# A change to a kernel

A Trainium2 kernel in raw Bass. Each change is traced through the code before it is run; then its result is given, and at the end why.

## The inputs

From the reference program:

~~~python
kernel_name = 'mk_adj_preln_d2_adj_r2_6ce142'
_drawn_inputs = setup_inputs
def setup_inputs(seed: int=0):
    np.random.seed(seed)
    _w = jnp.asarray
    def _rec_inputs():
        import jax
        import jax.numpy as jnp
        _gk = jax.random.key(seed)
        x = -0.0002928 + 1 * jax.random.normal(jax.random.fold_in(_gk, 1), (4096, 256), jnp.float32)
        _w = (1.0 + jnp.arange(4096, dtype=jnp.float32)) ** (-0.5)
        _w = _w / _w.mean()
        _pij = jnp.clip(0.000488281 * _w[:, None] * _w[None, :], 0.0, 1.0)
        _a = jax.random.uniform(jax.random.fold_in(_gk, 2), (4096, 4096)) < _pij
        _af = _a.astype(jnp.float32)
        adj = _af
        return (x, adj)
    x, adj = _rec_inputs()
    def _L0_gnn_setup():
        import jax, jax.numpy as jnp
        import numpy as np
        N = 4096
        D_IN = 256
        HEADS = 8
        DPH = 256 // HEADS
        EDGE_P = 0.01
        key = jax.random.key(seed)
        k1, k2, k3 = jax.random.split(key, 3)
        H = jax.random.normal(k1, (N, D_IN), dtype=jnp.float32)
        adj = (jax.random.uniform(k2, (N, N)) < EDGE_P).astype(jnp.float32)
        limit = float(np.sqrt(6.0 / (D_IN + DPH)))
        W = jax.random.uniform(k3, (HEADS, D_IN, DPH), jnp.float32, -limit, limit)
        b = jnp.zeros((HEADS, DPH), jnp.float32)
        return {'H': H, 'adj': adj, 'W': W, 'b': b}
    _L0_gnn_all = _L0_gnn_setup()
    _L0_gnn_in = {k: v for k, v in _L0_gnn_all.items() if k in ('W', 'b')}
    del _L0_gnn_all
    def _L1_gnn_setup():
        import jax, jax.numpy as jnp
        import numpy as np
        N = 4096
        DIN = 256
        DOUT = 256
        key = jax.random.key(seed)
        k1, k2, k3 = jax.random.split(key, 3)
        H_in = jax.random.normal(k1, (N, DIN), dtype=jnp.float32)
        u = jax.random.uniform(k2, (N, N), dtype=jnp.float32)
        upper = (u < 0.005).astype(jnp.float32)
        upper = jnp.triu(upper, k=1)
        A = upper + upper.T
        limit = np.sqrt(6.0 / (DIN + DOUT)).astype(np.float32)
        W = jax.random.uniform(k3, (DIN, DOUT), dtype=jnp.float32, minval=-limit, maxval=limit)
        return {'H_in': H_in, 'A': A, 'W': W}
    _L1_gnn_all = _L1_gnn_setup()
    _L1_gnn_in = {k: v for k, v in _L1_gnn_all.items() if k in ('W',)}
    del _L1_gnn_all
    return {'x': x, 'adj': adj, 'L0_gnn_W': _L0_gnn_in['W'], 'L0_gnn_b': _L0_gnn_in['b'], 'L1_gnn_W': _L1_gnn_in['W']}
def setup_inputs(seed=0):
    import zlib
    import numpy as np
    out = dict(_drawn_inputs(seed))
    spreads = {'L0_gnn_b': (0.0, 0.1)}
    factors = {}
    for name, (base, spread) in spreads.items():
        noise = np.random.default_rng([zlib.crc32(name.encode()), seed]).standard_normal(out[name].shape)
        drawn = base * np.exp(spread * noise) if base else spread * noise
        out[name] = jnp.asarray(drawn.astype(out[name].dtype))
    for name, factor in factors.items():
        out[name] = (out[name] * factor).astype(out[name].dtype)
    return out
~~~

## The kernel

This version passes the check below.

~~~python
from contextlib import ExitStack
import concourse.bass as bass
from concourse import mybir
from concourse.alu_op_type import AluOpType as ALU
DT = mybir.dt
ACT = mybir.ActivationFunctionType
P = 128
N = 4096
D = 256
BLOCKS = N // P
CHUNK = 512
CHUNKS = N // CHUNK
BATCH = CHUNK // P
GROUP_BLOCKS = 2
GROUP = GROUP_BLOCKS * CHUNK
GROUPS = BLOCKS // GROUP_BLOCKS
STAGES = 4
RING = 8
KEPT_FIRST, KEPT_LAST = 1, CHUNKS - 2
KEPT = KEPT_LAST - KEPT_FIRST + 1
ALL0 = CHUNKS * GROUPS
CHECKS0 = KEPT * GROUPS
H_SCALE = 2.0 ** 11
A_UNIT = 2.0 ** -14
S_UNSCALE = 1.0 / (H_SCALE * A_UNIT)
EPS = 1e-5
BYTE_UNIT = 4.0
STEPS0 = (BATCH + 5) + 6 + 1
def position(c, g):
    return 2 * g + c if isinstance(c, int) and c < 2 else c * GROUPS + g
def ring_use(layer, c, g):
    return (2 * layer + (c != 0)) * GROUPS + g
def load_index(layer, c, g):
    if layer == 0:
        return position(c, g)
    return ALL0 + (c != 0) * GROUPS + g
class Chain:
    def __init__(self, engine, sem):
        self.engine, self.sem, self.base, self.count = engine, sem, 0, 0
    def step(self, instruction):
        instruction.then_inc(self.sem, 1)
        self.count += 1
    def settle(self):
        self.engine.wait_ge(self.sem, self.base + self.count)
    def link(self, instruction):
        self.step(instruction)
        self.settle()
def build(nc, x_in, adj_in, w0_in, w1_in, b_in, out):
    with ExitStack() as ctx:
        def sb(name, shape, dt):
            return ctx.enter_context(nc.sbuf_tensor(name, shape, dt))
        def sem(name):
            return ctx.enter_context(nc.semaphore(name))
        kept = sb("kept", [P, KEPT * GROUPS * GROUP], DT.float8e5)
        ring = sb("ring", [P, RING * GROUP], DT.float8e5)
        stage = sb("stage", [P, STAGES, GROUP], DT.float32)
        hsplit = sb("hsplit", [P, BLOCKS, 2, D], DT.float16)
        xs = sb("xs", [P, BLOCKS, D], DT.float32)
        w = sb("w", [P, 2, D], DT.float32)
        st = sb("st", [P, 2, CHUNK], DT.float32)
        bias = sb("bias", [P, D], DT.float32)
        hfull = sb("hfull", [P, 2, BATCH, D], DT.float32)
        bad_out = sb("bad_out", [P, GROUP], DT.uint8)
        bad = sb("bad", [P, ALL0], DT.float32)
        byte_sum = sb("byte_sum", [P, 2, GROUP // 2], DT.uint16)
        edge_sum = sb("edge_sum", [P, 2, CHUNK], DT.bfloat16)
        per_edge = sb("per_edge", [P, 1], DT.bfloat16)
        eye = sb("eye", [P, P], DT.float32)
        eye8 = sb("eye8", [P, P], DT.float8e5)
        bn = sb("bn", [P, BATCH, 6], DT.float32)
        mean_twice = sb("mean_twice", [P, 2, BATCH], DT.float32)
        mean_diff = sb("mean_diff", [P, BATCH], DT.float32)
        m2_sum = sb("m2_sum", [P, BATCH], DT.float32)
        radicand = sb("radicand", [P, 2, CHUNKS, 2 * BATCH], DT.float32)
        root = sb("root", [P, 2, CHUNKS, 2 * BATCH], DT.float32)
        inv = sb("inv", [P, 2, CHUNKS, 2 * BATCH], DT.float32)
        newton = sb("newton", [P, 2 * BATCH], DT.float32)
        norm_scale = sb("norm_scale", [P, 2, BLOCKS], DT.float32)
        norm_bias = sb("norm_bias", [P, 2, BLOCKS], DT.float32)
        ps_s = [[ctx.enter_context(nc.psum_tensor(f"ps_s{a}{q}", [P, CHUNK], DT.float32)) for q in range(2)]
                for a in range(3)]
        ps_w = [ctx.enter_context(nc.psum_tensor(f"ps_w{j}", [P, CHUNK], DT.float32)) for j in range(2)]
        ps_deg = ps_w[0][:, D:D + BATCH]
        kept16 = kept[:].bitcast(DT.uint16)
        kept32 = kept[:].bitcast(DT.uint32)
        ring16 = ring[:].bitcast(DT.uint16)
        ring32 = ring[:].bitcast(DT.uint32)
        eye32 = eye8[:].bitcast(DT.uint32)
        x_loaded = [sem(f"x_loaded{b}") for b in range(CHUNKS)]
        staged = [sem(f"staged{s}") for s in range(STAGES)]
        w_loaded = sem("w_loaded")
        bias_loaded = sem("bias_loaded")
        cast_done = sem("cast_done")
        check_done = sem("check_done")
        deg_added = sem("deg_added")
        edge_sums = sem("edge_sums")
        pe_groups = sem("pe_groups")
        s_evacuated = sem("s_evacuated")
        w_product = sem("w_product")
        w_read = sem("w_read")
        degrees_read = sem("degrees_read")
        radicand_ready = sem("radicand_ready")
        root_ready = sem("root_ready")
        norm_ready = sem("norm_ready")
        h_ready = sem("h_ready")
        split_ready = sem("split_ready")
        biased = sem("biased")
        consts = sem("consts")
        diag_added = sem("diag_added")
        out_ready = sem("out_ready")
        stored = sem("stored")
        dve_step = sem("dve_step")
        block = ctx.enter_context(nc.Block())
        def tile8(c, g):
            if KEPT_FIRST <= c <= KEPT_LAST:
                o = ((c - KEPT_FIRST) * GROUPS + g) * GROUP
                return kept[:, o:o + GROUP]
            s = g % RING
            return ring[:, s * GROUP:(s + 1) * GROUP]
        @block.sync
        def _(sp):
            def load(c, g, n, casts, checks=None):
                s = n % STAGES
                if casts is not None:
                    sp.wait_ge(cast_done, casts)
                if checks is not None:
                    sp.nop(nofuse=True)
                    sp.wait_ge(check_done, checks)
                src = adj_in[c, :, g * GROUP:(g + 1) * GROUP] if isinstance(c, int) else \
                    adj_in[bass.ds(c, 1), :, g * GROUP:(g + 1) * GROUP].rearrange("a p f -> (a p) f")
                sp.dma_start(stage[:, s, :], src).then_inc(staged[s], 16)
            def load_x(b):
                sp.dma_start(xs[:, b * BATCH:(b + 1) * BATCH, :],
                             x_in[:, b * BATCH * D:(b + 1) * BATCH * D].rearrange("p (j d) -> p j d", d=D)
                             ).then_inc(x_loaded[b], 16)
            def load_w(w_in):
                sp.dma_start(w[:], w_in.rearrange("(q p) e -> p q e", p=P)).then_inc(w_loaded, 16)
            def free_of(n):
                before = n - STAGES
                return (None, None) if before < 0 else (before + 1, before // 2 + 1 if before % 2 else None)
            load_x(0)
            for n in range(2 * GROUPS):
                load(n % 2, n // 2, n, *free_of(n))
                if n % 4 == 1 and n // 4 + 1 < CHUNKS:
                    load_x(n // 4 + 1)
                if n == 3:
                    sp.dma_start(bias[:], b_in.partition_broadcast(P)).then_inc(bias_loaded, 16)
                if n == 15:
                    load_w(w0_in)
            for g in range(GROUPS):
                n = 2 * GROUPS + g
                load(2, g, n, *(free_of(n) if g < STAGES else (n - STAGES + 1, GROUPS + g - STAGES + 1)))
            with sp.Fori(3, KEPT_LAST + 1) as c:
                for g in range(GROUPS):
                    load(c, g, g, c * GROUPS + (g - STAGES + 1), (c - 1) * GROUPS + (g - STAGES + 1))
            for g in range(GROUPS):
                n = load_index(0, CHUNKS - 1, g)
                load(CHUNKS - 1, g, n, n - STAGES + 1, min(CHECKS0, CHECKS0 + g - STAGES + 1))
            for c in (0, CHUNKS - 1):
                for g in range(GROUPS):
                    n = load_index(1, c, g)
                    load(c, g, n, n - STAGES + 1, max(CHECKS0, CHECKS0 + n - ALL0 - STAGES + 1))
                    if c == 0 and g == 4:
                        sp.wait_ge(w_product, CHUNKS * BATCH)
                        load_w(w1_in)
        @block.tensor
        def _(pe):
            def w_products(layer, c):
                pe.wait_ge(s_evacuated, layer * (2 * CHUNKS) + 2 * (c + 1))
                pe.wait_ge(w_loaded, layer * 16 + 16)
                def degrees():
                    pe.wait_ge(edge_sums, c + 1)
                    for i in range(BATCH):
                        nc.tensor.matmul(ps_deg[:, i:i + 1], edge_sum[:, c % 2, i * P:(i + 1) * P], per_edge[:],
                                         start=True, stop=True)
                for j in range(BATCH):
                    if j >= 2 or c > 0:
                        pe.wait_ge(w_read, layer * (CHUNKS * BATCH) + (c * BATCH + j - 1))
                    if j == 2:
                        pe.wait_ge(degrees_read, c + 1)
                    if j == 0 and isinstance(layer, int):
                        if layer == 0:
                            degrees()
                    elif j == 0:
                        with pe.If(layer == 0):
                            degrees()
                    for q in range(2):
                        last = nc.tensor.matmul(ps_w[j % 2][:, 0:D], st[:, q, j * P:(j + 1) * P], w[:, q, :],
                                                start=q == 0, stop=q == 1)
                    last.then_inc(w_product, 1)
            def products(layer, c, g):
                if c == 0 and g % 2 == 0:
                    pe.wait_ge(split_ready, layer * CHUNKS + (g // 2 + 1))
                if g // 2 == c:
                    pe.wait_ge(diag_added, layer * (c + 1) + 1)
                pe.wait_ge(cast_done, position(c, g) + 1)
                if not KEPT_FIRST <= c <= KEPT_LAST:
                    again = load_index(1, c, g) - load_index(0, c, g)
                    pe.wait_ge(cast_done, layer * again + (position(c, g) + 1))
                pe.nop(nofuse=True)
                for i in range(GROUP_BLOCKS):
                    m = g * GROUP_BLOCKS + i
                    for q in range(2):
                        for part in range(2):
                            last = nc.tensor.matmul(
                                ps_s[c % 3][q][:], hsplit[:, m, part, q * P:(q + 1) * P],
                                tile8(c, g)[:, i * CHUNK:(i + 1) * CHUNK],
                                start=m == 0 and part == 0, stop=m == BLOCKS - 1 and part == 1)
                last.then_inc(pe_groups, 1)
            pe.wait_ge(consts, 3)
            with pe.Fori(0, 2) as layer:
                for g in range(GROUPS):
                    products(layer, 0, g)
                    if g == 0:
                        with pe.If(layer == 1):
                            w_products(0, CHUNKS - 1)
                    products(layer, 1, g)
                for c in range(2, CHUNKS):
                    for g in range(GROUPS):
                        products(layer, c, g)
                        if c == 2 and g == 1:
                            w_products(layer, 0)
                        if c == 2 and g == 6:
                            w_products(layer, 1)
                        if c > 2 and g == 1:
                            w_products(layer, c - 1)
            w_products(1, CHUNKS - 1)
        @block.scalar
        def _(act):
            act.wait_ge(consts, 2)
            act.activation(eye8[:], eye[:], ACT.Copy, scale=A_UNIT, saturate=False).then_inc(diag_added, 1)
            def cast(layer, c, g):
                n = load_index(layer, c, g)
                act.wait_ge(staged[n % STAGES], 16 * (n // STAGES + 1))
                if not KEPT_FIRST <= c <= KEPT_LAST:
                    u = ring_use(layer, c, g) - RING
                    if u >= 0:
                        ulayer, rest = divmod(u, 2 * GROUPS)
                        uc, ug = (CHUNKS - 1) * (rest // GROUPS), rest % GROUPS
                        act.wait_ge(pe_groups, ulayer * ALL0 + position(uc, ug) + 1)
                        act.wait_ge(deg_added, min(ALL0, ulayer * ALL0 + position(uc, ug) + 1))
                nc.scalar.activation(tile8(c, g), stage[:, n % STAGES, :], ACT.Copy, scale=A_UNIT,
                                     saturate=False).then_inc(cast_done, 1)
            def square_roots(layer, b):
                k = 4 if layer == 0 else 8
                act.wait_ge(radicand_ready, layer * CHUNKS + b + 1)
                nc.scalar.activation(root[:, layer, b, 0:k], radicand[:, layer, b, 0:k], ACT.Sqrt
                                     ).then_inc(root_ready, 1)
            def normalise(layer, b):
                act.wait_ge(norm_ready, layer * CHUNKS + b + 1)
                if layer * CHUNKS + b >= 2:
                    act.wait_ge(split_ready, layer * CHUNKS + b - 1)
                for j in range(BATCH):
                    m = b * BATCH + j
                    last = nc.scalar.activation(hfull[:, b % 2, j, :], xs[:, m, :], ACT.Relu,
                                                bias=norm_bias[:, layer, m:m + 1], scale=norm_scale[:, layer, m:m + 1])
                last.then_inc(h_ready, 1)
            def evacuate(layer, c):
                k = layer * CHUNKS + c
                act.wait_ge(pe_groups, layer * ALL0 + position(c, GROUPS - 1) + 1)
                if k > 0:
                    act.wait_ge(w_product, BATCH * k)
                for q in range(2):
                    nc.scalar.activation(st[:, q, :], ps_s[c % 3][q][:], ACT.Copy, scale=S_UNSCALE
                                         ).then_inc(s_evacuated, 1)
            square_roots(0, 0)
            normalise(0, 0)
            for b in range(CHUNKS):
                cast(0, 0, 2 * b)
                cast(0, 1, 2 * b)
                if b + 1 < CHUNKS:
                    square_roots(0, b + 1)
                cast(0, 0, 2 * b + 1)
                if b + 1 < CHUNKS:
                    normalise(0, b + 1)
                cast(0, 1, 2 * b + 1)
            for g in range(GROUPS):
                cast(0, 2, g)
                if g == 2:
                    evacuate(0, 0)
                if g == 6:
                    evacuate(0, 1)
                if g == 10:
                    square_roots(1, 0)
                if g == 15:
                    square_roots(1, 1)
            for c in range(3, CHUNKS - 1):
                for g in range(GROUPS):
                    cast(0, c, g)
                    if g == 7:
                        evacuate(0, c - 1)
                    if g == 13:
                        square_roots(1, c - 1)
            for g in range(GROUPS):
                cast(0, CHUNKS - 1, g)
                if g == 7:
                    evacuate(0, CHUNKS - 2)
                if g == 9:
                    square_roots(1, CHUNKS - 2)
                if g in (10, 12, 14):
                    normalise(1, (g - 10) // 2)
            for g in range(STAGES):
                cast(1, 0, g)
                if g < 2:
                    normalise(1, 3 + g)
            evacuate(0, CHUNKS - 1)
            normalise(1, 5)
            square_roots(1, CHUNKS - 1)
            cast(1, 0, STAGES)
            normalise(1, 6)
            cast(1, 0, STAGES + 1)
            normalise(1, 7)
            for g in range(STAGES + 2, GROUPS):
                cast(1, 0, g)
            for g in range(RING):
                cast(1, CHUNKS - 1, g)
            for c in range(CHUNKS - 1):
                evacuate(1, c)
            for g in range(RING, GROUPS):
                cast(1, CHUNKS - 1, g)
            evacuate(1, CHUNKS - 1)
        @block.vector
        def _(dve):
            chain = Chain(dve, dve_step)
            def statistics(layer, b):
                turn = b % 2 if layer == 0 else 0
                if layer == 0 and b > 0:
                    dve.wait_ge(radicand_ready, b)
                if layer == 0 and b > 1:
                    dve.wait_ge(norm_ready, b - 1)
                for j in range(BATCH):
                    chain.step(nc.vector.bn_stats(bn[:, j, :], block_of(xs, b * BATCH + j)))
                mean_even, m2_even, mean_odd, m2_odd = (bn[:, :, i] for i in (1, 2, 4, 5))
                chain.settle()
                chain.step(nc.vector.tensor_tensor(mean_twice[:, turn], mean_even, mean_odd, ALU.add))
                chain.step(nc.vector.tensor_tensor(mean_diff[:], mean_even, mean_odd, ALU.subtract))
                chain.step(nc.vector.tensor_tensor(m2_sum[:], m2_even, m2_odd, ALU.add))
                chain.settle()
                chain.step(nc.vector.scalar_tensor_tensor(out=mean_diff[:], in0=mean_diff[:], scalar=0.25,
                                                          in1=mean_diff[:], op0=ALU.mult, op1=ALU.mult))
                chain.step(nc.vector.tensor_scalar(m2_sum[:], m2_sum[:], 1.0 / D, EPS, ALU.mult, ALU.add))
                chain.settle()
                nc.vector.tensor_tensor(part_of(radicand, layer, b, 0, BATCH), m2_sum[:], mean_diff[:], ALU.add
                                        ).then_inc(radicand_ready, 1)
            def block_of(t, m):
                return t[:, m, :] if isinstance(m, int) else t[:, bass.ds(m, 1), :].rearrange("p a d -> p (a d)")
            def part_of(t, layer, b, lo, hi):
                v = t[:, layer]
                return v[:, b, lo:hi] if isinstance(b, int) else \
                    v[:, bass.ds(b, 1), lo:hi].rearrange("p a d -> p (a d)")
            def four_of(t, layer, b):
                v = t[:, layer, :]
                return v[:, b * BATCH:(b + 1) * BATCH] if isinstance(b, int) else v[:, bass.ds(b * BATCH, BATCH)]
            def scales(layer, b, between=()):
                between = list(between)
                def link(instruction):
                    chain.step(instruction)
                    if between:
                        between.pop(0)()
                    chain.settle()
                k = BATCH * (layer + 1)
                rad, iv = part_of(radicand, layer, b, 0, k), part_of(inv, layer, b, 0, k)
                nw = newton[:, 0:k]
                dve.wait_ge(root_ready, b + (layer * CHUNKS + 1))
                link(nc.vector.reciprocal(iv, part_of(root, layer, b, 0, k)))
                link(nc.vector.tensor_tensor(nw, iv, iv, ALU.mult))
                link(nc.vector.tensor_tensor(nw, nw, rad, ALU.mult))
                link(nc.vector.tensor_scalar(nw, nw, -0.5, 1.5, ALU.mult, ALU.add))
                link(nc.vector.tensor_tensor(iv, iv, nw, ALU.mult))
                if layer == 0:
                    link(nc.vector.tensor_scalar(four_of(norm_scale, 0, b), iv, H_SCALE, None, ALU.mult))
                else:
                    link(nc.vector.scalar_tensor_tensor(
                        out=four_of(norm_scale, 1, b), in0=part_of(inv, 1, b, 0, BATCH), scalar=H_SCALE,
                        in1=part_of(inv, 1, b, BATCH, 2 * BATCH), op0=ALU.mult, op1=ALU.mult))
                nc.vector.scalar_tensor_tensor(
                    out=four_of(norm_bias, layer, b), in0=mean_twice[:, b % 2 if layer == 0 else 0], scalar=-0.5,
                    in1=four_of(norm_scale, layer, b), op0=ALU.mult, op1=ALU.mult).then_inc(norm_ready, 1)
                for work in between:
                    work()
            def split(layer, b):
                dve.wait_ge(h_ready, layer * CHUNKS + b + 1)
                if layer == 1:
                    dve.wait_ge(pe_groups, (CHUNKS - 1) * GROUPS + 2 * b + 2)
                high, low = (hsplit[:, b * BATCH:(b + 1) * BATCH, i, :] for i in range(2))
                chain.link(nc.vector.tensor_copy(high, hfull[:, b % 2]))
                nc.vector.tensor_tensor(low, hfull[:, b % 2], high, ALU.subtract).then_inc(split_ready, 1)
            def check(index, n, staged_count):
                s = n % STAGES
                dve.wait_ge(staged[s], staged_count)
                if not (isinstance(index, int) and index == 0):
                    dve.wait_ge(check_done, index)
                column = bad[:, index:index + 1] if isinstance(index, int) else bad[:, bass.ds(index, 1)]
                nc.vector.scalar_tensor_tensor(out=bad_out[:], in0=stage[:, s, :], scalar=1.0, in1=stage[:, s, :],
                                               op0=ALU.is_equal, op1=ALU.not_equal, accum_out=column
                                               ).then_inc(check_done, 1)
            def add_degrees(c, g, turn):
                dve.wait_ge(cast_done, position(c, g) + 1)
                words = GROUP // 2
                if not isinstance(c, int):
                    tile = kept16[:, bass.ds(c * (GROUPS * words) + (g - GROUPS * KEPT_FIRST) * words, words)]
                elif KEPT_FIRST <= c <= KEPT_LAST:
                    tile = kept16[:, ((c - KEPT_FIRST) * GROUPS + g) * words:((c - KEPT_FIRST) * GROUPS + g + 1) * words]
                else:
                    tile = ring16[:, g % RING * words:(g % RING + 1) * words]
                total = byte_sum[:, turn]
                if g == 0:
                    if not (isinstance(c, int) and c < 2):
                        dve.wait_ge(edge_sums, c - 1)
                    nc.vector.tensor_copy(total, tile).then_inc(deg_added, 1)
                else:
                    dve.wait_ge(deg_added, position(c, g) - (isinstance(c, int) and c < 2))
                    nc.vector.tensor_tensor(total, total, tile, ALU.add).then_inc(deg_added, 1)
            def fold_degrees(c, turn):
                half = GROUP // 4
                low, high = byte_sum[:, turn, 0:half], byte_sum[:, turn, half:]
                dve.wait_ge(deg_added, position(c, GROUPS - 1) + 1)
                chain.link(nc.vector.tensor_tensor(low, low, high, ALU.add))
                nc.vector.tensor_copy(edge_sum[:, turn], low.bitcast(DT.uint8)).then_inc(edge_sums, 1)
            def epilogue0(c):
                dve.wait_ge(biased, c + 1)
                dve.wait_ge(w_product, c * BATCH + 1)
                nc.vector.tensor_scalar(part_of(radicand, 1, c, BATCH, 2 * BATCH), ps_deg, 1.0, None, ALU.add
                                        ).then_inc(degrees_read, 1)
                for j in range(BATCH):
                    dve.wait_ge(w_product, c * BATCH + (j + 1))
                    rows = block_of(xs, c * BATCH + j)
                    nc.vector.tensor_tensor(rows, ps_w[j % 2][:, 0:D], rows, ALU.add).then_inc(w_read, 1)
                dve.wait_ge(radicand_ready, c + CHUNKS)
                dve.wait_ge(norm_ready, c + CHUNKS)
                dve.wait_ge(w_read, c * BATCH + BATCH)
                dve.nop(nofuse=True)
                statistics(1, c)
            def epilogue1(c):
                if not (isinstance(c, int) and c == 0):
                    dve.wait_ge(out_ready, c)
                for j in range(BATCH):
                    dve.wait_ge(w_product, c * BATCH + (CHUNKS * BATCH + j + 1))
                    nc.vector.tensor_scalar(hfull[:, 0, j, :], ps_w[j % 2][:, 0:D], part_of(inv, 1, c, BATCH + j, BATCH + j + 1),
                                            0.0, ALU.mult, ALU.max).then_inc(w_read, 1)
                dve.wait_ge(w_read, c * BATCH + (CHUNKS * BATCH + BATCH))
                rows = xs[:, c * BATCH:(c + 1) * BATCH, :] if isinstance(c, int) else xs[:, bass.ds(c * BATCH, BATCH), :]
                nc.vector.tensor_tensor(rows, hfull[:, 0], rows, ALU.add).then_inc(out_ready, 1)
            dve.wait_ge(x_loaded[0], 16)
            statistics(0, 0)
            scales(0, 0)
            for b in range(CHUNKS):
                split(0, b)
                work = []
                for g in (2 * b, 2 * b + 1):
                    n = position(1, g)
                    work.append(lambda g=g, n=n: check(g, n, 16 * (n // STAGES + 1)))
                    work.append(lambda g=g: add_degrees(0, g, 0))
                    work.append(lambda g=g: add_degrees(1, g, 1))
                if b + 1 < CHUNKS:
                    dve.wait_ge(x_loaded[b + 1], 16)
                    statistics(0, b + 1)
                    work.pop(0)()
                    scales(0, b + 1, work[:3])
                    work = work[3:]
                for piece in work:
                    piece()
            fold_degrees(0, 0)
            fold_degrees(1, 1)
            def checked_chunk(c, turn, staged_base):
                for g in range(GROUPS):
                    check((c - 1) * GROUPS + g, g, staged_base + 16 * (g // STAGES + 1))
                    add_degrees(c, g, turn)
                    if isinstance(c, int) and c == 2:
                        if g == 6:
                            epilogue0(0)
                        if g == 9:
                            scales(1, 0)
                    elif g == 3:
                        scales(1, c - 2)
                    if g == 12:
                        epilogue0(c - 1)
                fold_degrees(c, turn)
            checked_chunk(2, 0, 2 * 16 * GROUPS // STAGES)
            before = chain.count
            with dve.Fori(3, KEPT_LAST, 2) as c:
                chain.base, chain.count = (c - 3) * STEPS0 + before, 0
                checked_chunk(c, 1, c * (16 * GROUPS // STAGES))
                checked_chunk(c + 1, 0, (c + 1) * (16 * GROUPS // STAGES))
                assert chain.count == 2 * STEPS0, chain.count
            chain.base, chain.count = 0, before + (KEPT_LAST - 2) * STEPS0
            for g in range(GROUPS):
                add_degrees(CHUNKS - 1, g, 1)
                if g == 1:
                    scales(1, CHUNKS - 3)
                if g == 8:
                    epilogue0(CHUNKS - 2)
                if g == 9:
                    scales(1, CHUNKS - 2)
                if g in (11, 13, 15):
                    split(1, (g - 11) // 2)
            fold_degrees(CHUNKS - 1, 1)
            def check1(c, g):
                n = load_index(1, c, g)
                check(CHECKS0 + n - ALL0, n, 16 * (n // STAGES + 1))
            for g in range(STAGES):
                check1(0, g)
                if g == 1:
                    split(1, 3)
            split(1, 4)
            epilogue0(CHUNKS - 1)
            split(1, 5)
            scales(1, CHUNKS - 1)
            split(1, 6)
            check1(0, STAGES)
            split(1, 7)
            for g in range(STAGES + 1, GROUPS):
                check1(0, g)
            for g in range(8):
                check1(CHUNKS - 1, g)
            epilogue1(0)
            with dve.Fori(1, CHUNKS - 2) as c:
                epilogue1(c)
            for g in range(8, 12):
                check1(CHUNKS - 1, g)
            epilogue1(CHUNKS - 2)
            for g in range(12, GROUPS):
                check1(CHUNKS - 1, g)
            epilogue1(CHUNKS - 1)
        @block.gpsimd
        def _(pool):
            pool.memset(eye[:], 0.0).then_inc(consts, 1)
            pool.wait_ge(consts, 1)
            pool.affine_select(out=eye[:], in_=eye[:], compare_op=ALU.not_equal, fill=1.0, base=0,
                               pattern=[[-1, P]], channel_multiplier=1).then_inc(consts, 1)
            pool.memset(per_edge[:], 1.0 / BYTE_UNIT).then_inc(consts, 1)
            pool.wait_ge(bias_loaded, 16)
            for b in range(CHUNKS):
                rows = xs[:, b * BATCH:(b + 1) * BATCH, :]
                pool.wait_ge(h_ready, b + 1)
                pool.tensor_tensor(rows, rows, bias[:].unsqueeze(1).to_broadcast([P, BATCH, D]), ALU.add
                                   ).then_inc(biased, 1)
            diagonals = BATCH
            step = (CHUNK + P) // 4
            def add_eye(words, base):
                for j in range(diagonals):
                    o = base + j * step
                    d = words[:, o:o + P // 4] if isinstance(o, int) else words[:, bass.ds(o, P // 4)]
                    last = nc.gpsimd.tensor_tensor(d, d, eye32, ALU.add)
                last.then_inc(diag_added, 1)
            pool.wait_ge(diag_added, 1)
            pool.wait_ge(cast_done, ALL0 + 2)
            add_eye(ring32, 0)
            with pool.Fori(KEPT_FIRST, KEPT_LAST + 1) as c:
                tile_words = GROUP // 4
                add_eye(kept32, (c - KEPT_FIRST) * (GROUPS * tile_words) + c * (2 * tile_words))
            for b in range(CHUNKS - 1):
                pool.wait_ge(out_ready, b + 1)
                pool.dma_start(out[:, b * BATCH * D:(b + 1) * BATCH * D],
                               xs[:, b * BATCH:(b + 1) * BATCH, :].rearrange("p j d -> p (j d)")).then_inc(stored, 16)
            pool.wait_ge(cast_done, ALL0 + 2 * GROUPS)
            add_eye(ring32, (GROUPS - 2) % RING * (GROUP // 4))
            b = CHUNKS - 1
            pool.wait_ge(out_ready, b + 1)
            pool.dma_start(out[:, b * BATCH * D:(b + 1) * BATCH * D],
                           xs[:, b * BATCH:(b + 1) * BATCH, :].rearrange("p j d -> p (j d)")).then_inc(stored, 16)
            pool.wait_ge(stored, 16 * CHUNKS)
def kernel(x, adj, L0_gnn_W, L0_gnn_b, L1_gnn_W):
    import numpy as np
    import concourse.bacc as bacc
    from concourse.bass_utils import run_bass_kernel_spmd
    x, adj, w0, b0, w1 = (np.asarray(a) for a in (x, adj, L0_gnn_W, L0_gnn_b, L1_gnn_W))
    arrays = {
        "x_in": np.ascontiguousarray(x.reshape(BLOCKS, P, D).transpose(1, 0, 2)).reshape(P, BLOCKS * D),
        "adj_in": np.ascontiguousarray(adj.reshape(CHUNKS, CHUNK, BLOCKS, P).transpose(0, 3, 2, 1)
                                       ).reshape(CHUNKS, P, BLOCKS * CHUNK),
        "w0_in": np.ascontiguousarray(w0.transpose(1, 0, 2)).reshape(D, D),
        "w1_in": np.ascontiguousarray(w1),
        "b_in": np.ascontiguousarray(b0).reshape(D),
    }
    nc = bacc.Bacc("TRN2", target_bir_lowering=False, num_devices=1)
    ins = [nc.dram_tensor(k, v.shape, DT.float32, kind="ExternalInput").ap() for k, v in arrays.items()]
    out = nc.dram_tensor("out", (P, BLOCKS * D), DT.float32, kind="ExternalOutput").ap()
    build(nc, *ins, out)
    r = run_bass_kernel_spmd(nc, [arrays], core_ids=[0])
    return np.ascontiguousarray(r.results[0]["out"].reshape(P, BLOCKS, D).transpose(1, 0, 2)).reshape(N, D)
~~~

## The check

Each version is built for the chip and then run in the instruction-level simulator with its race detector on. The run must end, and the outputs must be finite and agree with the reference within bounds. A version can fail by a data race, a semaphore race, a deadlock, NaN or inf, wrong values, a read of memory that it has not written, or a refusal by the build. The simulator fills memory that was never written with NaN and refuses most reads of bytes that still belong to an earlier tile. The race detector takes semaphore waits and drains, with what follows from them, as order. Queue order serves between TensorE's matmuls and transposes, except in the row-tile case below; on another engine it does not order a compute instruction's write after an earlier compute instruction's read, whatever the distance. It also counts as data races, when nothing orders them, two engines on one PSUM bank and 32-partition quadrant, reads included; two matmuls from different row tiles of one tiling mode into one bank and quadrant; and two Pool instructions in which different Q7 cores both read or both write the same 16 partitions, the cores being counted from each operand's start partition. A wait on an engine's compute instruction covers its earlier compute instructions. Most reads of SBUF or PSUM bytes last written under another tensor's name are refused, padding included.

## Change 1, to the kernel above

~~~diff
--- before.py
+++ after.py
@@ -103,6 +103,7 @@
         root_ready = sem("root_ready")
         norm_ready = sem("norm_ready")
         h_ready = sem("h_ready")
+        high_ready = sem("high_ready")
         split_ready = sem("split_ready")
         biased = sem("biased")
         consts = sem("consts")
@@ -139,10 +140,11 @@
                 before = n - STAGES
                 return (None, None) if before < 0 else (before + 1, before // 2 + 1 if before % 2 else None)
             load_x(0)
+            load_x(1)
             for n in range(2 * GROUPS):
                 load(n % 2, n // 2, n, *free_of(n))
-                if n % 4 == 1 and n // 4 + 1 < CHUNKS:
-                    load_x(n // 4 + 1)
+                if n % 4 == 1 and n // 4 + 2 < CHUNKS:
+                    load_x(n // 4 + 2)
                 if n == 3:
                     sp.dma_start(bias[:], b_in.partition_broadcast(P)).then_inc(bias_loaded, 16)
                 if n == 15:
@@ -165,29 +167,29 @@
                         load_w(w1_in)
         @block.tensor
         def _(pe):
-            def w_products(layer, c):
-                pe.wait_ge(s_evacuated, layer * (2 * CHUNKS) + 2 * (c + 1))
-                pe.wait_ge(w_loaded, layer * 16 + 16)
+            def w_products(layer, c, j):
                 def degrees():
                     pe.wait_ge(edge_sums, c + 1)
                     for i in range(BATCH):
                         nc.tensor.matmul(ps_deg[:, i:i + 1], edge_sum[:, c % 2, i * P:(i + 1) * P], per_edge[:],
                                          start=True, stop=True)
-                for j in range(BATCH):
-                    if j >= 2 or c > 0:
-                        pe.wait_ge(w_read, layer * (CHUNKS * BATCH) + (c * BATCH + j - 1))
-                    if j == 2:
-                        pe.wait_ge(degrees_read, c + 1)
-                    if j == 0 and isinstance(layer, int):
-                        if layer == 0:
-                            degrees()
-                    elif j == 0:
-                        with pe.If(layer == 0):
-                            degrees()
-                    for q in range(2):
-                        last = nc.tensor.matmul(ps_w[j % 2][:, 0:D], st[:, q, j * P:(j + 1) * P], w[:, q, :],
-                                                start=q == 0, stop=q == 1)
-                    last.then_inc(w_product, 1)
+                if j == 0:
+                    pe.wait_ge(s_evacuated, layer * (2 * CHUNKS) + 2 * (c + 1))
+                    pe.wait_ge(w_loaded, layer * 16 + 16)
+                if j >= 2 or c > 0:
+                    pe.wait_ge(w_read, layer * (CHUNKS * BATCH) + (c * BATCH + j - 1))
+                if j == 2:
+                    pe.wait_ge(degrees_read, c + 1)
+                if j == 0 and isinstance(layer, int):
+                    if layer == 0:
+                        degrees()
+                elif j == 0:
+                    with pe.If(layer == 0):
+                        degrees()
+                for q in range(2):
+                    last = nc.tensor.matmul(ps_w[j % 2][:, 0:D], st[:, q, j * P:(j + 1) * P], w[:, q, :],
+                                            start=q == 0, stop=q == 1)
+                last.then_inc(w_product, 1)
             def products(layer, c, g):
                 if c == 0 and g % 2 == 0:
                     pe.wait_ge(split_ready, layer * CHUNKS + (g // 2 + 1))
@@ -211,20 +213,21 @@
             with pe.Fori(0, 2) as layer:
                 for g in range(GROUPS):
                     products(layer, 0, g)
-                    if g == 0:
+                    if g % 2 == 0 and g // 2 < BATCH:
                         with pe.If(layer == 1):
-                            w_products(0, CHUNKS - 1)
+                            w_products(0, CHUNKS - 1, g // 2)
                     products(layer, 1, g)
                 for c in range(2, CHUNKS):
                     for g in range(GROUPS):
                         products(layer, c, g)
-                        if c == 2 and g == 1:
-                            w_products(layer, 0)
-                        if c == 2 and g == 6:
-                            w_products(layer, 1)
-                        if c > 2 and g == 1:
-                            w_products(layer, c - 1)
-            w_products(1, CHUNKS - 1)
+                        if c == 2 and 1 <= g <= BATCH:
+                            w_products(layer, 0, g - 1)
+                        if c == 2 and 7 <= g < 7 + BATCH:
+                            w_products(layer, 1, g - 7)
+                        if c > 2 and g % 2 == 1 and g // 2 < BATCH:
+                            w_products(layer, c - 1, g // 2)
+            for j in range(BATCH):
+                w_products(1, CHUNKS - 1, j)
         @block.scalar
         def _(act):
             act.wait_ge(consts, 2)
@@ -255,6 +258,11 @@
                     last = nc.scalar.activation(hfull[:, b % 2, j, :], xs[:, m, :], ACT.Relu,
                                                 bias=norm_bias[:, layer, m:m + 1], scale=norm_scale[:, layer, m:m + 1])
                 last.then_inc(h_ready, 1)
+                if layer == 1:
+                    act.wait_ge(pe_groups, (CHUNKS - 1) * GROUPS + 2 * b + 2)
+                act.wait_ge(h_ready, layer * CHUNKS + b + 1)
+                nc.scalar.activation(hsplit[:, b * BATCH:(b + 1) * BATCH, 0, :], hfull[:, b % 2], ACT.Copy
+                                     ).then_inc(high_ready, 1)
             def evacuate(layer, c):
                 k = layer * CHUNKS + c
                 act.wait_ge(pe_groups, layer * ALL0 + position(c, GROUPS - 1) + 1)
@@ -265,50 +273,49 @@
                                          ).then_inc(s_evacuated, 1)
             square_roots(0, 0)
             normalise(0, 0)
+            square_roots(0, 1)
             for b in range(CHUNKS):
-                cast(0, 0, 2 * b)
-                cast(0, 1, 2 * b)
-                if b + 1 < CHUNKS:
-                    square_roots(0, b + 1)
-                cast(0, 0, 2 * b + 1)
+                for g in (2 * b, 2 * b + 1):
+                    cast(0, 0, g)
+                    cast(0, 1, g)
+                if b + 2 < CHUNKS:
+                    square_roots(0, b + 2)
                 if b + 1 < CHUNKS:
                     normalise(0, b + 1)
-                cast(0, 1, 2 * b + 1)
             for g in range(GROUPS):
                 cast(0, 2, g)
-                if g == 2:
+                if g == 0:
                     evacuate(0, 0)
                 if g == 6:
                     evacuate(0, 1)
-                if g == 10:
+                if g == 8:
                     square_roots(1, 0)
-                if g == 15:
+                if g == 14:
                     square_roots(1, 1)
             for c in range(3, CHUNKS - 1):
                 for g in range(GROUPS):
                     cast(0, c, g)
-                    if g == 7:
+                    if g == 4:
                         evacuate(0, c - 1)
-                    if g == 13:
+                    if g == 14:
                         square_roots(1, c - 1)
             for g in range(GROUPS):
                 cast(0, CHUNKS - 1, g)
-                if g == 7:
+                if g == 4:
                     evacuate(0, CHUNKS - 2)
-                if g == 9:
+                if g == 13:
                     square_roots(1, CHUNKS - 2)
                 if g in (10, 12, 14):
                     normalise(1, (g - 10) // 2)
             for g in range(STAGES):
                 cast(1, 0, g)
-                if g < 2:
+                if g < 3:
                     normalise(1, 3 + g)
             evacuate(0, CHUNKS - 1)
-            normalise(1, 5)
+            normalise(1, 6)
+            cast(1, 0, STAGES)
+            cast(1, 0, STAGES + 1)
             square_roots(1, CHUNKS - 1)
-            cast(1, 0, STAGES)
-            normalise(1, 6)
-            cast(1, 0, STAGES + 1)
             normalise(1, 7)
             for g in range(STAGES + 2, GROUPS):
                 cast(1, 0, g)
@@ -379,11 +386,8 @@
                 for work in between:
                     work()
             def split(layer, b):
-                dve.wait_ge(h_ready, layer * CHUNKS + b + 1)
-                if layer == 1:
-                    dve.wait_ge(pe_groups, (CHUNKS - 1) * GROUPS + 2 * b + 2)
+                dve.wait_ge(high_ready, layer * CHUNKS + b + 1)
                 high, low = (hsplit[:, b * BATCH:(b + 1) * BATCH, i, :] for i in range(2))
-                chain.link(nc.vector.tensor_copy(high, hfull[:, b % 2]))
                 nc.vector.tensor_tensor(low, hfull[:, b % 2], high, ALU.subtract).then_inc(split_ready, 1)
             def check(index, n, staged_count):
                 s = n % STAGES
@@ -417,20 +421,20 @@
                 dve.wait_ge(deg_added, position(c, GROUPS - 1) + 1)
                 chain.link(nc.vector.tensor_tensor(low, low, high, ALU.add))
                 nc.vector.tensor_copy(edge_sum[:, turn], low.bitcast(DT.uint8)).then_inc(edge_sums, 1)
-            def epilogue0(c):
-                dve.wait_ge(biased, c + 1)
-                dve.wait_ge(w_product, c * BATCH + 1)
-                nc.vector.tensor_scalar(part_of(radicand, 1, c, BATCH, 2 * BATCH), ps_deg, 1.0, None, ALU.add
-                                        ).then_inc(degrees_read, 1)
-                for j in range(BATCH):
-                    dve.wait_ge(w_product, c * BATCH + (j + 1))
-                    rows = block_of(xs, c * BATCH + j)
-                    nc.vector.tensor_tensor(rows, ps_w[j % 2][:, 0:D], rows, ALU.add).then_inc(w_read, 1)
-                dve.wait_ge(radicand_ready, c + CHUNKS)
-                dve.wait_ge(norm_ready, c + CHUNKS)
-                dve.wait_ge(w_read, c * BATCH + BATCH)
-                dve.nop(nofuse=True)
-                statistics(1, c)
+            def epilogue0(c, j):
+                dve.wait_ge(w_product, c * BATCH + (j + 1))
+                if j == 0:
+                    dve.wait_ge(biased, c + 1)
+                    nc.vector.tensor_scalar(part_of(radicand, 1, c, BATCH, 2 * BATCH), ps_deg, 1.0, None, ALU.add
+                                            ).then_inc(degrees_read, 1)
+                rows = block_of(xs, c * BATCH + j)
+                nc.vector.tensor_tensor(rows, ps_w[j % 2][:, 0:D], rows, ALU.add).then_inc(w_read, 1)
+                if j == BATCH - 1:
+                    dve.wait_ge(radicand_ready, c + CHUNKS)
+                    dve.wait_ge(norm_ready, c + CHUNKS)
+                    dve.wait_ge(w_read, c * BATCH + BATCH)
+                    dve.nop(nofuse=True)
+                    statistics(1, c)
             def epilogue1(c):
                 if not (isinstance(c, int) and c == 0):
                     dve.wait_ge(out_ready, c)
@@ -441,9 +445,10 @@
                 dve.wait_ge(w_read, c * BATCH + (CHUNKS * BATCH + BATCH))
                 rows = xs[:, c * BATCH:(c + 1) * BATCH, :] if isinstance(c, int) else xs[:, bass.ds(c * BATCH, BATCH), :]
                 nc.vector.tensor_tensor(rows, hfull[:, 0], rows, ALU.add).then_inc(out_ready, 1)
-            dve.wait_ge(x_loaded[0], 16)
-            statistics(0, 0)
-            scales(0, 0)
+            for b in range(2):
+                dve.wait_ge(x_loaded[b], 16)
+                statistics(0, b)
+                scales(0, b)
             for b in range(CHUNKS):
                 split(0, b)
                 work = []
@@ -452,14 +457,14 @@
                     work.append(lambda g=g, n=n: check(g, n, 16 * (n // STAGES + 1)))
                     work.append(lambda g=g: add_degrees(0, g, 0))
                     work.append(lambda g=g: add_degrees(1, g, 1))
-                if b + 1 < CHUNKS:
-                    dve.wait_ge(x_loaded[b + 1], 16)
-                    statistics(0, b + 1)
-                    work.pop(0)()
-                    scales(0, b + 1, work[:3])
-                    work = work[3:]
-                for piece in work:
-                    piece()
+                work.pop(0)()
+                if b + 2 < CHUNKS:
+                    dve.wait_ge(x_loaded[b + 2], 16)
+                    statistics(0, b + 2)
+                    scales(0, b + 2, work)
+                else:
+                    for piece in work:
+                        piece()
             fold_degrees(0, 0)
             fold_degrees(1, 1)
             def checked_chunk(c, turn, staged_base):
@@ -467,14 +472,17 @@
                     check((c - 1) * GROUPS + g, g, staged_base + 16 * (g // STAGES + 1))
                     add_degrees(c, g, turn)
                     if isinstance(c, int) and c == 2:
-                        if g == 6:
-                            epilogue0(0)
-                        if g == 9:
+                        if 2 <= g < 2 + BATCH:
+                            epilogue0(0, g - 2)
+                        if g == 7:
                             scales(1, 0)
-                    elif g == 3:
-                        scales(1, c - 2)
-                    if g == 12:
-                        epilogue0(c - 1)
+                        if 9 <= g < 9 + BATCH:
+                            epilogue0(1, g - 9)
+                    else:
+                        if g == 3:
+                            scales(1, c - 2)
+                        if g % 2 == 1 and 5 <= g < 5 + 2 * BATCH:
+                            epilogue0(c - 1, (g - 5) // 2)
                 fold_degrees(c, turn)
             checked_chunk(2, 0, 2 * 16 * GROUPS // STAGES)
             before = chain.count
@@ -488,26 +496,30 @@
                 add_degrees(CHUNKS - 1, g, 1)
                 if g == 1:
                     scales(1, CHUNKS - 3)
-                if g == 8:
-                    epilogue0(CHUNKS - 2)
-                if g == 9:
+                if g % 2 == 1 and 5 <= g < 5 + 2 * BATCH:
+                    epilogue0(CHUNKS - 2, (g - 5) // 2)
+                if g == 13:
                     scales(1, CHUNKS - 2)
-                if g in (11, 13, 15):
-                    split(1, (g - 11) // 2)
+                if g in (12, 14, 15):
+                    split(1, (12, 14, 15).index(g))
             fold_degrees(CHUNKS - 1, 1)
             def check1(c, g):
                 n = load_index(1, c, g)
                 check(CHECKS0 + n - ALL0, n, 16 * (n // STAGES + 1))
-            for g in range(STAGES):
-                check1(0, g)
-                if g == 1:
-                    split(1, 3)
+            split(1, 3)
+            check1(0, 0)
             split(1, 4)
-            epilogue0(CHUNKS - 1)
+            check1(0, 1)
             split(1, 5)
+            check1(0, 2)
+            epilogue0(CHUNKS - 1, 0)
+            check1(0, 3)
+            for j in range(1, BATCH):
+                epilogue0(CHUNKS - 1, j)
+                if j == 1:
+                    split(1, 6)
+            check1(0, STAGES)
             scales(1, CHUNKS - 1)
-            split(1, 6)
-            check1(0, STAGES)
             split(1, 7)
             for g in range(STAGES + 1, GROUPS):
                 check1(0, g)
~~~

### Trace

1. The hunks, in order.
 - A new semaphore `high_ready`.
 - SP: `load_x(1)` moves to the front, and each later `load_x` comes one batch earlier (`n // 4 + 2`).
 - PE: `w_products` takes a `j` and issues one of four products per call (banks `ps_w[j % 2]`, semaphores `w_product`, `w_read`, `degrees_read`, `s_evacuated`).
 - PE loop: the four calls are spread over groups. Chunk 7 of layer 0 goes to `g` = 0, 2, 4, 6 of layer 1's chunk 0.
 - ACT `normalise`: it now writes the high half of `hsplit` and increments `high_ready`, with the `pe_groups` wait moved here.
 - ACT schedule: the places of casts, square roots, evacuations and normalisations change.
 - DVE `split`: it loses its copy and one chain link.
 - DVE `epilogue0`: it takes a `j`.
 - DVE prologue: two batches of statistics run ahead, and the per-batch work is regrouped.
 - DVE chunks and tail: the placement of `epilogue0`, `scales`, `split` and `check1` changes.

2. `x` loads. Does every batch still load once? Batches 0 and 1 are loaded at the front; n = 1, 5, ..., 21 give 2..7. Each has its own semaphore `x_loaded[b]`, and DVE waits for 16 before `statistics(0, b)`. Closed.

3. High half on ACT. `act.wait_ge(h_ready, layer * CHUNKS + b + 1)` orders the read of `hfull` after its four writes. The output is fp16 in SBUF from fp32, legal for ACTIVATE.
 - Can layer 1 overwrite blocks that PE still reads? For b = 2 the wait is 112 + 6 = 118, which is after `products(0, 7, 5)`, the last reader of blocks 8..11. The low write follows through `high_ready`.
 - Can `normalise(b+2)` overwrite `hfull[b % 2]` while the copy reads it? It waits for `split_ready >= b + 1`, and `split(b)` waited for `high_ready >= b + 1`. This is ordered.

4. Early statistics. `mean_twice[:, b % 2]` for b = 2 needs `scales(0, 0)` finished: `norm_ready >= 1` is awaited. `m2_sum` and `mean_diff` are guarded by `radicand_ready >= b`. `newton` is settled within each `scales`. At b = 0, ACT reaches `square_roots(0, 2)` after casts n = 0..3, whose loads need nothing, so `scales(0, 2)` gets its root. No hazard here.

5. Chain count. A steady chunk has 9 steps of statistics, 6 of scales and 1 fold: 16 = `STEPS0`. The assert asks for 32 for two chunks and gets it. The removed link in `split` lies outside the loop. The constant holds.

6. PSUM in steady chunks. In chunk 3, PE issues `w_products(2, j)` at g = 1, 3, 5, 7; DVE takes them at g = 5, 7, 9, 11.
 - j = 2 writes `ps_w[0]` after `w_read >= 9` and `degrees_read >= 3`, so both DVE reads of that bank are over.
 - j = 3 waits for `w_read >= 10`.
 - `evacuate(0, 3)` rewrites `st` after `w_product >= 12`.
 Engines on one bank stay apart by semaphores.

7. Chunk 7 of layer 0. ACT's `normalise(1, 0)` at g = 10 needs `pe_groups >= 114`. `square_roots(1, 6)` after cast 13 needs `statistics(1, 6)`, from DVE's g = 11, which needs `w_product >= 28`, which PE gives after `products(0, 7, 7)`. Cast 7 is already issued, and `w_read >= 26` comes from DVE g = 7. It proceeds. `split(1, 0..2)` at 12, 14, 15 follow the matching `normalise`.

8. Start of layer 1. ACT: cast(1,0,0), normalise 3, cast 1, normalise 4, cast 2, normalise 5 (needs `split_ready >= 12`, given by `split(1, 3)`, DVE's first item after the fold), cast 3, `evacuate(0, 7)`. PE after `products(1, 0, 0)` runs `w_products(0, 7, 0)` with `s_evacuated >= 16`, giving `w_product` = 29. After g = 2 it gives 30. These go through.

9. The fourth product. When can `w_product` reach 32? PE issues it at `if g % 2 == 0 and g // 2 < BATCH`, with g = 6, after `products(1, 0, 6)`. That call waits on `cast_done`: `again` = 134 - 12 = 122, so 122 + 13 = 135, which is met only by `cast(1, 0, 6)`. Before it, `cast(1, 0, 5)` makes 134.

10. Where does ACT issue that cast? The order is `cast(1, 0, STAGES)`, `cast(1, 0, STAGES + 1)`, `square_roots(1, CHUNKS - 1)`, `normalise(1, 7)`, and then the loop from g = 6. `square_roots(1, 7)` waits for `radicand_ready >= 16`. That comes from `statistics(1, 7)` at the end of `epilogue0(7, 3)`, which waits for `w_product >= 7 * 4 + 4` = 32. So PE's fourth product waits for cast 6, cast 6 sits behind the square root on ACT's queue, and the square root waits through DVE for the fourth product. This is a cycle.

11. SP as a second witness. After `load(0, 4, ...)` of layer 1 it executes `sp.wait_ge(w_product, CHUNKS * BATCH)`, value 32, and only then `load_w(w1_in)` and the load for g = 5. PE's path to the fourth product needs `products(1, 0, 5)`, hence `cast(1, 0, 5)`, n = 133, `staged[1]` at 16 * 34. That load is behind SP's wait. So PE stops already at g = 5 with `w_product` at 31 at most. In the old code all four products came after g = 0, so neither wait closed a loop.

12. Can anything release it? `w_product` is incremented only on PE by these matmuls, and PE cannot pass `products(1, 0, 5)`. `staged[1]` gets its next 16 only from SP, which is blocked. No schedule escapes, since each queue takes its waits in program order.

13. Weighing. The accesses before this point are ordered by the waits in steps 3 to 7. The cycle SP → PE → ACT → SP in step 11 is certain on every schedule, and the one in step 10 repeats it. The forecast is a run that stops in layer 1's first chunk, with SP waiting for `w_product` 32, ACT for `staged[1]`, PE for `cast_done` and DVE for `w_product` 32.

Verdict before the run: it deadlocks (chance of passing: 2 in 100).

### Result

The version deadlocked.

~~~text
DeadlockException: Deadlock detected!
simulate(): machine quiescent with 6 timeline(s) still parked — deadlock:
  Core 0: SP waits for PE, PE waits for ACT, ACT waits for SP.
  The program has branches, so an instruction said to be still to come may never run.
  Core 0: SP is stuck at I-496 (DMACopy, kernel.py:138): w_product (Sem120) is 31 and must be >= 32. PE I-647 (Matmult, kernel.py:190) adds 1 on each pass of its loop, and PE is stuck in that loop at I-794; 35 more instructions would add to it.
  Core 0: PE is stuck at I-794 (EventSemaphore, just before kernel.py:207): cast_done (Sem114) is 133 and must be >= 134. ACT I-2897 (Activation, kernel.py:245) would add 1, but comes 1 instruction after I-2896, where ACT is stuck; 26 more instructions would add to it.
  Core 0: ACT is stuck at I-2896 (EventSemaphore, just before kernel.py:245): staged1 (Sem109) is 528 and must be >= 544. SP I-500 (DMACopy, kernel.py:132) would add 16, but comes 2 instructions after I-496, where SP is stuck; 6 more instructions would add to it.
  Core 0: PL is stuck at I-4967 (DMACopy, kernel.py:566): out_ready (Sem132) is 0 and must be >= 1. DVE I-4787 (TensorTensor, kernel.py:447) would add 1, but comes 65 instructions after I-4684, where DVE is stuck; 3 more instructions would add to it.
  Core 0: DVE is stuck at I-4684 (TensorTensor, kernel.py:431): w_product (Sem120) is 31 and must be >= 32. PE I-647 (Matmult, kernel.py:190) adds 1 on each pass of its loop, and PE is stuck in that loop at I-794; 35 more instructions would add to it.
~~~

## Trying a fix

Step 11 found it: SP waits for `w_product` 32 at 31, PE for `cast_done` 134 at 133, and ACT for `staged1` 544 at 528. Step 10's second cycle shares the late fourth product. Issuing products at `g` = 0 to 3 breaks both and keeps the spread.

~~~diff
--- before.py
+++ after.py
@@ -214,7 +214,7 @@
                 for g in range(GROUPS):
                     products(layer, 0, g)
-                    if g % 2 == 0 and g // 2 < BATCH:
+                    if g < BATCH:
                         with pe.If(layer == 1):
-                            w_products(0, CHUNKS - 1, g // 2)
+                            w_products(0, CHUNKS - 1, g)
                     products(layer, 1, g)
                 for c in range(2, CHUNKS):
~~~

The fourth product now needs only cast 3 of layer 1's chunk 0, whose load precedes SP's wait. It needs `w_read` 30, given after `check1(0, 3)`, also already loaded. The first product still precedes `products(1, 1, 0)`, so `ps_s[1]` is evacuated first. Cast 5 and the last square root can follow. Bank guards and counts are unchanged. The remaining risk is a race in the reordered tail that the stopped run never reached. Chance of passing: 88 in 100.

The patched version passed the check.

The run confirms that products after `g` = 0 to 3 remove the cycle at its root, with no wait added; on a chip the patched version was not run. It gives up the two-group spacing for one-group spacing. Another place to mend is SP's `if c == 0 and g == 4:`, moved to `g == 6`, together with ACT's `square_roots(1, CHUNKS - 1)` and `normalise(1, 7)` moved behind cast 6; that pair is untested.

## Why change 1 failed

The deciding rule comes from the code: each queue passes its waits in order, so work behind a wait cannot supply what the wait needs. Before the change all four products followed `g == 0`, ahead of any group whose load stands behind SP's wait. A chip would hang too; the Trainium skill's page "Debugging Trainium Hangs" names unsatisfiable semaphore waits as a cause.

The trace in hindsight. The forecast was right, and step 11 decided it; the four parked waits that step 13 lists match the message, which also shows Pool waiting for `out_ready` behind DVE.

Step 10's longer cycle, through ACT's `square_roots(1, 7)` and DVE's `epilogue0(7, 3)`, is sound in the code, but the run stopped on the SP cycle first, so it was not run by itself. The patched version lacks it: the fourth product comes after `g` = 3, before that square root is reached on ACT. That version keeps the early statistics, the ACT copy into `hsplit` and the schedules of steps 2 to 8, apart from the place of chunk 7's later products on PE, and passes, which settles those doubts for the simulator only.

To carry over. When products are spread over later loop trips, find every wait on their count, full or partial, including one on a load queue. Check that nothing the producing queue must pass before the product that meets such a wait, in its own trip or an earlier one, needs work queued behind that wait.
